# A change to a kernel

A Trainium2 kernel in raw Bass. Each change is traced through the code before it is run; then its result is given, and at the end why.

## The inputs

The reference program's inputs, by name, type and shape:

~~~text
L0_attn_hidden_states: float32 [4, 256, 512]
L0_attn_Wq: float32 [512, 512]
L0_attn_Wk: float32 [128, 512]
L0_attn_Wv: float32 [128, 512]
L0_attn_Wo: float32 [512, 512]
L0_ffn_w_gate: float32 [8, 170, 64]
L0_ffn_w_up: float32 [8, 170, 64]
L0_ffn_w_down: float32 [8, 64, 170]
L1_attn_Wq: float32 [512, 512]
L1_attn_Wk: float32 [512, 512]
L1_attn_Wv: float32 [512, 512]
L1_attn_Wo: float32 [512, 512]
L1_ffn_qweight: int32 [64, 512]
L1_ffn_qzeros: int32 [4, 64]
L1_ffn_scales: float16 [4, 512]
L1_ffn_g_idx: int32 [512]
L1_ffn_bias: float16 [512]
L2_attn_Wq: float32 [512, 512]
L2_attn_Wk: float32 [512, 128]
L2_attn_Wv: float32 [512, 128]
L2_attn_Wo: float32 [512, 512]
L2_ffn_w1: float32 [1792, 512]
L2_ffn_w1_scale: float32 [14, 4]
L2_ffn_w3: float32 [1792, 512]
L2_ffn_w3_scale: float32 [14, 4]
L2_ffn_w2: float32 [512, 1792]
L2_ffn_w2_scale: float32 [4, 14]
L3_attn_Wq: float32 [512, 512]
L3_attn_Wk: float32 [512, 128]
L3_attn_Wv: float32 [512, 128]
L3_attn_Wo: float32 [512, 512]
L3_ffn_U1: float32 [512, 128]
L3_ffn_V1: float32 [128, 2752]
L3_ffn_U2: float32 [1376, 128]
L3_ffn_V2: float32 [128, 512]
L3_ffn_b1: float32 [2752]
L3_ffn_b2: float32 [512]
~~~

## The kernel

This version passes the check below. Parts that the changes do not touch are left out, as marked.

~~~python
from contextlib import ExitStack
import concourse.bass as bass
import numpy as np
from concourse import mybir
F32 = mybir.dt.float32
F32R = mybir.dt.float32r
BF16 = mybir.dt.bfloat16
F16 = mybir.dt.float16
I32 = mybir.dt.int32
ALU = mybir.AluOpType
ACT = mybir.ActivationFunctionType
AX = mybir.AxisListType
P = 128
D = 512
KC = D // P
SEQS, SEQ = 4, 256
TILES = SEQS * SEQ // P
HEADS, HD = 32, 16
UNITS = 2 * SEQS
UH = 16
GROUPS = UH // 4
LEAD = GROUPS + 1
LAYERS = 4
GQA = [True, False, True, True]
CAUSAL = [True, False, True, True]
ROPE = [True, False, True, True]
# ... lines 27 to 58 left out
def ternary_pieces():
    pieces, gate_up, down, steps = [], [], [], []
    q = 0
    for j in range(HC0 + LAG[0]):
# ... lines 63 to 65 left out
        gate_up.append(len(pieces))
        if j >= LAG[0]:
            pieces.append((2, j - LAG[0]))
# ... lines 69 to 74 stand in the diff
    def __init__(self, nc, ctx, name, per_layer):
        self.sem = ctx.enter_context(nc.semaphore(name))
        self.per_layer = per_layer
    def at(self, layer, n):
        return self.sem, sum(self.per_layer[:layer]) + n
class Banks:
    def __init__(self, nc, ctx):
        self.ps = ctx.enter_context(nc.psum_tensor("bank", [P, 8, 512], F32))
        self.full = [ctx.enter_context(nc.semaphore(f"bank{i}_filled")) for i in range(8)]
        self.free = [ctx.enter_context(nc.semaphore(f"bank{i}_emptied")) for i in range(8)]
        self.uses = [0] * 8
        self.where = {}
        self.holder = [None] * 8
    def claim(self, key, bank, n=1):
        earlier = [self.emptied(k) for k in dict.fromkeys(self.holder[bank:bank + n]) if k is not None]
        self.where[key] = (bank, self.uses[bank], n)
        self.uses[bank] += 1
        self.holder[bank:bank + n] = [key] * n
        return self.tensor(key), earlier
    def tensor(self, key):
        bank, _, n = self.where[key]
        return self.ps[:, bank, :] if n == 1 else self.ps[:, bank:bank + n, :]
    def filled(self, key):
        bank, use, _ = self.where[key]
        return self.full[bank], use + 1
    def emptied(self, key):
        bank, use, _ = self.where[key]
        return self.free[bank], use + 1
    def fills(self, key):
        return self.full[self.where[key][0]]
    def empties(self, key):
        return self.free[self.where[key][0]]
def program(nc, a, out):
    ctx = ExitStack()
    with ctx:
        def sem(name):
            return ctx.enter_context(nc.semaphore(name))
# ... lines 112 to 114 left out
        def place(name, shape, dt, at=None):
# ... lines 116 to 128 left out
        def place_both(name, shape, at=None):
# ... lines 130 to 132 left out
        gate = place("gate", [P, TILES, D], F32)
        xn = [nc.alloc_sbuf_tensor_at(f"xn{i}", [P, D], F32, offset=names["gate"][0] + i * D * 4) for i in range(4)]
        ident = place("ident", [P, P], F32)
# ... lines 136 to 155 left out
        Wo_whole, Wo_lo = place_both("Wo_lo", [P, KC, D])
        Vflat_shared = [place(f"Vs{i}", [P, 2 * 5 * CELL + 32 - CELL], F32) for i in range(4)]
        whole_from = top[0]
        Wo_hi = place("Wo_hi", [P, KC, D], F32R)
# ... lines 160 to 201 left out
        A = [set_shared if shared_keys else set_whole for shared_keys in GQA]
        SBUF_END = 229344
        hidden_from = SBUF_END - (2 + 2 * HBUFS) * 512 * 4
        at = [hidden_from]
# ... lines 206 to 209 left out
        at = [shared]
# ... lines 211 to 221 left out
        at = [shared]
# ... lines 223 to 240 left out
        at = [shared]
# ... lines 242 to 251 left out
        at = [shared]
# ... lines 253 to 274 left out
        B = Banks(nc, ctx)
# ... lines 276 to 314 left out
        ctxT_high = mark("context_high", [TILES, 0, TILES, TILES])
# ... lines 316 to 325 left out
        x_done = mark("x_updated", [TILES] * 4)
# ... lines 327 to 334 left out
        def attention_weight_piece(p):
            return [W[:, p // 2] for W in ((Wqkv_hi, Wqkv_whole, Wqkv_lo) if p % 2 == 0 else (Wo_hi, Wo_whole, Wo_lo))]
        def key_slot(l, g, pl):
            return g // 2 if GQA[l] else 2 * g + pl
# ... lines 339 to 361 stand in the diff
                    ins.then_inc(B.fills(key), 1)
            def gate_up(l, e):
                n, j = divmod(e, HIDDEN_CHUNKS[l])
                tok = slice(n * 512, (n + 1) * 512)
                if l != 3 and j == 0:
                    pe.wait_ge(*B.emptied(("xT", l, 4 * n + 3)))
# ... lines 368 to 375 left out
                for which in range(2):
                    key = (("gate", "up")[which], l, n, j)
                    ps = claim(key, 2 * (e % 2) + which)
                    terms = []
# ... lines 380 to 387 left out
                    if l == 3:
                        w = W3_hi["V1"][:, which, j, :]
                        terms = [(w, PT_hi[:, n, :]), (w, PT_lo[:, n, :]), (W3_lo["V1"][:, which, j, :], PT_hi[:, n, :])]
                    for c, (lh, rh) in enumerate(terms):
                        ins = mm(ps[:], lh, rh, start=(c == 0), stop=(c == len(terms) - 1))
                    ins.then_inc(B.fills(key), 1)
            def down(l, e):
# ... lines 395 to 402 left out
                for t in range(4) if l != 3 else range(1):
                    tok = slice(t * P, (t + 1) * P)
                    if l == 3:
                        key, bank = ("low2", n), 4 + n
                        w = W3_hi["U2"][:, j, :]
                        terms = [(w, hh), (w, hl), (W3_lo["U2"][:, j, :], hh)]
                    else:
                        key, bank = ("out", l, 4 * n + t), 4 + t
                    if l == 0:
                        w = W0[2][:, j, :]
                        terms = [(hh[:, tok], w), (hl[:, tok], w)]
                    if l == 2:
                        w, wl = (y[e % W2BUFS][:, 2 * KC:3 * KC, :].rearrange("p n o -> p (n o)") for y in (W2_hi, W2_lo))
                        terms = [(hh[:, tok], w), (hh[:, tok], wl), (hl[:, tok], w)]
# ... lines 417 to 435 left out
            def low_rank_in(n):
# ... lines 437 to 441 left out
                for c in range(KC):
                    terms = [(W3_hi["U1"], xT_hi), (W3_hi["U1"], xT_lo), (W3_lo["U1"], xT_hi)]
# ... lines 444 to 453 left out
            def ffn(l):
                if l == 1:
                    pe.wait_ge(*deq.at(1, 12))
                    for c in range(KC):
                        for which, src in ((0, zf), (1, sf)):
                            key = ("group", c, which)
                            ps = claim(key, (2 * c + which) % 4)
                            mm(ps[:], onehot[:, c * P:(c + 1) * P], src[:], start=True, stop=True).then_inc(B.fills(key), 1)
                        if c == 1:
                            transposes(l, LATE_TILES, banks=(6, 7))
                    for t0 in (0, 4):
                        for c in range(KC):
                            for t in range(t0, t0 + 4):
                                key = ("out", l, t)
                                if c == 0:
                                    claim(key, 4 + t % 4)
                                    if t == t0:
                                        pe.wait_ge(*B.emptied(("xT", l, t0 + 3)))
# ... lines 472 to 477 left out
                                if c == KC - 1:
                                    mm(B.tensor(key), ones16[:], bias1[:], start=False, stop=True).then_inc(B.fills(key), 1)
# ... lines 480 to 499 left out
                for i, e in enumerate(range(2 * C - LAG[l], 2 * C)):
                    down(l, e)
                    if LAG[l] > 1:
                        project(l, *first[i], bank=(0, 1, 2)[i])
                for i in range(3 if LAG[l] > 1 else 2, 4):
# ... lines 505 to 511 stand in the diff
                        pe.wait_ge(*wqkv_low.at(l, KC))
                    else:
                        pe.wait_ge(att_in, 32 * (l + 1))
# ... lines 515 to 521 stand in the diff
                        if GQA[l]:
                            wh, wl = Wqkv_hi[:, c, hh, :], Wqkv_lo[:, c, hh, :]
                            xh, xl = xT_hi[:, c, tok], xT_lo[:, c, tok]
                            terms += [(xh, wh), (xh, wl), (xl, wh)]
                        else:
                            terms += [(xT_whole[:, c, tok], Wqkv1[:, c, hh, c0:c0 + width])]
# ... lines 528 to 541 stand in the diff
                                                  .rearrange("p h s -> p (h s)"), ident_r[:])
                    ins.then_inc(B.fills(key), 1)
# ... lines 544 to 559 stand in the diff
                        pe.wait_ge(*B.emptied(("qT", l, u, tau, g // 2)))
# ... lines 561 to 567 stand in the diff
                        ins = mm(ps[:, par, pl * nk:(pl + 1) * nk], A[l].qT[u % 2][r, 2 * g + pl, qb * P:(qb + 1) * P],
                                 A[l].kT[u % 2][r, key_slot(l, g, pl), 0:nk], start=(pl == 0),
                                 stop=(pl == 1 and not CAUSAL[l]))
                if CAUSAL[l]:
                    for j in range(2):
                        for par in range(2):
                            r = slice(64 * par, 64 * par + 64)
                            k0 = nk - P + 64 * j
                            dst = ps[:, par, 0:2 * nk].rearrange("p (h k) -> p h k", h=2)[:, :, k0:k0 + 64]
                            ins = mm(dst, cut_rows[r, j, :], cut_keys[r, j, :, :], start=False, stop=(j == 1))
# ... lines 578 to 595 stand in the diff
                        r = slice(64 * par, 64 * par + 64)
                        ins = mm(ps[:, par, pairs[0] * nq:pairs[1] * nq].rearrange("p (h q) -> p h q", h=n),
                                 A[l].kT[u % 2][r, key_slot(l, g, pairs[0]), kb * P:(kb + 1) * P],
                                 A[l].qT[u % 2][r, 2 * g + pairs[0]:2 * g + pairs[1], q0:SEQ], start=True, stop=True)
                ins.then_inc(B.fills(key), 1)
# ... lines 601 to 607 stand in the diff
                    pe.wait_ge(*B.emptied(("ST", l, u, g, 1)))
                for tau in range(2):
                    pe.wait_ge(*B.emptied(("qkv" if GQA[l] else "v", l, u, tau)))
                for kb in range(2):
                    q0 = kb * P if CAUSAL[l] else 0
                    for i in range(4):
                        kv = 2 * (i // 2) + g // 2 if GQA[l] else 8 * (i // 2) + 2 * g + i % 2
                        ins = mm(ps[32 * i:32 * i + 32, q0:SEQ], A[l].Vflat[u % 4][:, (kb * A[l].vh + kv) * CELL:(kb * A[l].vh + kv) * CELL + 32],
                                 A[l].probs[gi % 2][:, kb, i, q0:SEQ],
                                 start=(kb == 0), stop=(kb == 1))
# ... lines 618 to 702 stand in the diff
            weight_sum(1)
            transposes(0, (6, 7), banks=(4, 5, 6, 7))
# ... lines 705 to 708 left out
        def _(act):
            copy = ACT.Copy
            def empty(key, dst, src, func=copy, **kw):
                act.wait_ge(*B.filled(key))
                return nc.scalar.activation(dst, src, func, **kw)
            def split3(i):
                act.wait_ge(ffn_in[0], 16 * (1 + LOADS[1] + LOADS[3]))
                nc.scalar.activation(part3(W3_hi, i), part3(W3_whole, i), copy).then_inc(w_high.sem, 1)
            def transposes(l, tiles):
                for t in tiles:
                    key = ("xT", l, t)
                    act.wait_ge(*B.filled(key))
                    ps = B.tensor(key).rearrange("p (c t) -> p c t", c=KC)
                    tok = slice(t * P, (t + 1) * P)
                    if l == 1:
                        nc.scalar.activation(xT_whole[:, :, tok], ps, copy)
                        nc.scalar.activation(x1_hi[:, :, tok], ps, copy).then_inc(xT_high.sem, 1)
                    else:
                        nc.scalar.activation(xT_hi[:, :, tok], ps, copy).then_inc(xT_high.sem, 1)
# ... lines 728 to 732 left out
            def weights_high(e):
                act.wait_ge(*w_scaled.at(2, e + 1))
                nc.scalar.activation(W2_hi[e % W2BUFS][:], W2_whole[e % W2BUFS][:], copy).then_inc(w_high.sem, 1)
            def hidden(l, e):
                n, j = divmod(e, HIDDEN_CHUNKS[l])
                key = ("gate", l, n, j)
                act.wait_ge(*B.filled(key))
                if e >= 2:
                    act.wait_ge(*B.emptied(("up", l) + divmod(e - 2, HIDDEN_CHUNKS[l])))
# ... lines 742 to 814 left out
            def take_projection(l, u, tau):
                i = 2 * u + tau
                key = ("qkv", l, u, tau)
                ps = B.tensor(key)
                nqk = 20 if GQA[l] else 32
                act.wait_ge(*B.filled(key))
                if i >= 2 and GQA[l]:
                    act.wait_ge(*rope_part.at(l, 3 * (i - 1)))
                if i >= 2 and not GQA[l]:
                    act.wait_ge(*stack_lo.at(l, 2 * (i - 1)))
                ins = nc.scalar.activation(A[l].qk[i % 2][:, 0:nqk, :], ps[:, 0:nqk * HD].rearrange("p (h d) -> p h d", d=HD), copy)
                if GQA[l]:
                    nc.scalar.activation(A[l].V[u % 4][:, tau, 0:4, 0:HD], ps[:, 320:384].rearrange("p (h d) -> p h d", d=HD),
                                         copy).then_inc(B.empties(key), 1)
                else:
                    ins.then_inc(B.empties(key), 1)
                    key = ("v", l, u, tau)
                    act.wait_ge(*B.filled(key))
                    nc.scalar.activation(A[l].V[u % 4][:, tau, :, 0:HD],
                                         B.tensor(key)[:, 0:256].rearrange("p (h d) -> p h d", d=HD),
                                         copy).then_inc(B.empties(key), 1)
            def stack_high(l, u, tau):
# ... lines 837 to 840 left out
                else:
                    act.wait_ge(*B.emptied(("qkv", l, u, tau)))
# ... lines 843 to 846 left out
                if i >= 2:
                    pe_read = ("kT", l, u - 1, 1)
                    act.wait_ge(*B.filled(pe_read))
                dst = qs[:, :, 0:48].rearrange("p h (s d) -> p h s d", d=SPLIT)[:, :, 0:3:2, :]
                nc.scalar.activation(dst, src[:, 0:UH, :].unsqueeze(2).to_broadcast([P, UH, 2, HD]), copy).then_inc(stack_hi.sem, 1)
                nc.scalar.activation(ks[:, :, 0:32].rearrange("p n (s d) -> p n s d", d=SPLIT),
                                     src[:, UH:UH + n, :].unsqueeze(2).to_broadcast([P, n, 2, HD]), copy).then_inc(stack_hi.sem, 1)
            def take_stacks(l, u, half):
                for tau in range(2):
                    key = ("qT", l, u, tau, half)
                    act.wait_ge(*B.filled(key))
                    nc.scalar.activation(A[l].qT[u % 2][:, 4 * half:4 * half + 4, tau * P:(tau + 1) * P],
                                         B.tensor(key).rearrange("p (a t) -> p a t", a=4), copy).then_inc(B.empties(key), 1)
            def exponentials(l, u, g, kb):
                gi = GROUPS * u + g
                if gi >= 2:
                    act.wait_ge(*B.filled(("PV", l, gi - 2)))
                q0 = kb * P if CAUSAL[l] else 0
                nq = SEQ - q0
                key = ("ST", l, u, g, kb)
                act.wait_ge(*B.filled(key))
                nc.scalar.activation(A[l].probs[gi % 2][:, kb, :, q0:SEQ].rearrange("p (b h) q -> p b h q", b=2),
                                     B.tensor(key)[:, :, 0:2 * nq].rearrange("p b (h q) -> p b h q", h=2),
                                     ACT.Exp, scale=0.25).then_inc(B.empties(key), 1)
            def take_pv(l, gi):
# ... lines 872 to 883 stand in the diff
                    for tau in range(2):
                        take_projection(l, 0, tau)
                    for tau in range(2):
                        stack_high(l, 0, tau)
                for tau in range(2):
                    take_projection(l, 1, tau)
                for half in range(2):
# ... lines 891 to 916 stand in the diff
                    weights_high(0)
                    weights_high(1)
                if l + 1 == 3:
# ... lines 920 to 926 stand in the diff
            round_source(1)
            transposes(0, (6, 7))
# ... lines 929 to 932 left out
        def _(dve):
            v = nc.vector
            def row_statistics(l, b):
                for t in (2 * b, 2 * b + 1):
                    if l == 0:
                        dve.wait_ge(x_in[b], 16)
                    else:
                        dve.wait_ge(*x_done.at(l - 1, t + 1))
# ... lines 941 to 945 left out
                v.tensor_scalar(vareps[:, 2 * b:2 * b + 2], moments[:, 2 * b:2 * b + 2, 1], EPS, None,
                                ALU.add).then_inc(ln_var.sem, 1)
# ... lines 948 to 954 left out
            def transposed_low(l, b):
                for t in (2 * b, 2 * b + 1):
# ... lines 957 to 960 left out
                    v.tensor_tensor(xT_lo[:, :, tok], B.tensor(key).rearrange("p (c t) -> p c t", c=KC), high,
                                    ALU.subtract).then_inc(B.empties(key), 1)
            def scale_rows(l, b):
                dve.wait_ge(*ln_rstd.at(l, b + 1))
                for t in (2 * b, 2 * b + 1):
                    if t >= 4:
                        dve.wait_ge(*B.filled(("xT", l, t - 4)))
# ... lines 968 to 1066 left out
            def add_bias(n):
                for t in range(4 * n, 4 * n + 4):
# ... lines 1069 to 1072 left out
                    v.tensor_tensor(outb[t % 2][:], B.tensor(key), b2[:], ALU.add).then_inc(B.empties(key), 1)
            def ffn(l):
# ... lines 1075 to 1086 left out
                for e in range(2 * C):
# ... lines 1088 to 1090 left out
                    if l == 0 and e == 2:
                        dve.wait_ge(const_in, 16 * CONSTS)
                        v.tensor_copy(ident_r[:], ident[:]).then_inc(mask_set.sem, 1)
# ... lines 1094 to 1107 left out
                    if 0 <= p < 2 * KC and p % 2 == 0:
                        hi, whole, lo = attention_weight_piece(p)
                        dve.wait_ge(*att_high.at(l, p + 1))
                        v.tensor_tensor(lo, whole, hi.bitcast(F32), ALU.subtract).then_inc(wqkv_low.sem, 1)
                rope(l, 0, 0)
                if l == 3:
                    low_rank_low(3, ("low2", 1), ZT_hi[:, 1, :], ZT_lo[:, 1, :])
# ... lines 1115 to 1127 stand in the diff
                if i >= 2:
                    dve.wait_ge(*rope_done.at(l, i - 1))
                    dve.wait_ge(*stack_hi.at(l, HI * (i - 1)))
                    dve.wait_ge(*stack_lo.at(l, 2 * (i - 1)))
                src, tc, ts = A[l].qk[i % 2], A[l].rc[i % 2], A[l].rs[i % 2]
                half = HD // 2
                v.tensor_tensor(tc[:], src[:, 0:20, :], cosT[l][:, tau, :].unsqueeze(1).to_broadcast([P, 20, HD]),
                                ALU.mult).then_inc(rope_part.sem, 1)
                v.tensor_tensor(ts[:, :, 0:half], src[:, 0:20, half:HD],
                                sinT[l][:, tau, 0:half].unsqueeze(1).to_broadcast([P, 20, half]), ALU.mult).then_inc(rope_part.sem, 1)
                v.tensor_tensor(ts[:, :, half:HD], src[:, 0:20, 0:half],
                                sinT[l][:, tau, half:HD].unsqueeze(1).to_broadcast([P, 20, half]), ALU.mult).then_inc(rope_part.sem, 1)
                dve.wait_ge(*rope_part.at(l, 3 * (i + 1)))
                v.tensor_tensor(A[l].qkr[i % 2][:], tc[:], ts[:], ALU.add).then_inc(rope_done.sem, 1)
            def row_max(l, gi, qb):
                u, g = divmod(gi, GROUPS)
                nk = (qb + 1) * P if CAUSAL[l] else SEQ
                key = ("S", l, u, g, qb)
                dve.wait_ge(*B.filled(key))
                v.tensor_reduce(A[l].negmax[u % 2][:, qb, :].rearrange("p (b h) -> p b h", b=2)[:, :, 2 * g:2 * g + 2],
                                B.tensor(key)[:, :, 0:2 * nk].rearrange("p b (h k) -> p b h k", h=2),
                                AX.X, ALU.max, negate=True).then_inc(B.empties(key), 1)
            def take_key_stacks(l, u, half):
                key = ("kT", l, u, half)
                dve.wait_ge(*B.filled(key))
                n = A[l].kn // 2
                dst = A[l].kT[u % 2][:, n * half:n * half + n, :]
                if GQA[l]:
                    v.tensor_copy(dst[:, 0, :], B.tensor(key)[:, 0:SEQ]).then_inc(B.empties(key), 1)
                else:
                    v.tensor_copy(dst.rearrange("p s (t q) -> p t s q", t=2),
                                  B.tensor(key).rearrange("p t (s q) -> p t s q", s=n)).then_inc(B.empties(key), 1)
            def take_max(l, u):
                key = ("mT", l, u)
                dve.wait_ge(*B.filled(key))
                v.tensor_copy(A[l].negmaxT[u % 2][:], B.tensor(key)[0:UH, 0:SEQ]).then_inc(B.empties(key), 1)
            def context(l, gi):
                u, g = gi // GROUPS, gi % GROUPS
                b, hh = u // 2, u % 2
                key = ("ctx", l, gi)
                dve.wait_ge(*B.filled(key))
                ps = B.tensor(key)[:, 0:2 * P].rearrange("p (q i r) -> p q i r", q=2, i=4)
                if gi >= 2:
                    dve.wait_ge(*B.emptied(("ctx", l, gi - 2)))
                v.reciprocal(A[l].recip[gi % 2][:], ps[:, :, :, HD]).then_inc(rs_ready.sem, 1)
                dve.wait_ge(*rs_ready.at(l, gi + 1))
# ... lines 1174 to 1187 stand in the diff
                    for tau in range(2):
                        rope(l, 1, tau)
                for half in range(2):
                    take_key_stacks(l, 0, half)
                for gi in range(GROUPS):
                    for qb in range(2):
# ... lines 1194 to 1228 stand in the diff
                    scale_weights(0)
                    scale_weights(1)
                if l + 1 == 1:
                    unpack()
# ... lines 1233 to 1240 stand in the diff
            row_statistics(0, 0)
            row_statistics(0, 1)
            scale_rows(0, 0)
# ... lines 1244 to 1267 left out
        def _(pool):
# ... lines 1269 to 1273 left out
            def weights_low(l, i):
# ... lines 1275 to 1279 left out
                gp.tensor_tensor(lo, whole, hi.bitcast(F32), ALU.subtract).then_inc(w_low.sem, 1)
# ... lines 1281 to 1357 left out
        def _(sp):
# ... lines 1359 to 1421 left out
def layouts(inputs):
# ... lines 1423 to 1431 left out
    keys = np.zeros((64, 2, 2, 64), np.float32)
    keys[:] = np.where(r[None, :] > r[:, None], np.float32(NEG), np.float32(0))[:, None, None, :]
    keys[63, 1] = NEG
# ... lines 1435 to 1448 left out
    halves = np.concatenate([np.arange(0, HD, 2), np.arange(1, HD, 2)])
# ... lines 1450 to 1466 left out
    for name, key in (("Wg0", "w_gate"), ("Wu0", "w_up")):
# ... lines 1468 to 1516 left out
~~~

## The check

Each version is built for the chip and then run in the instruction-level simulator with its race detector on. The run must end, and the outputs must be finite and agree with the reference within bounds. A version can fail by a data race, a semaphore race, a deadlock, NaN or inf, wrong values, a read of memory that it has not written, or a refusal by the build. The simulator fills memory that was never written with NaN and refuses most reads of bytes that still belong to an earlier tile.

## Change 1, to the kernel above

~~~diff
--- before.py
+++ after.py
@@ -69,6 +69,22 @@
             down.append(len(pieces))
         steps.append(len(pieces))
     return pieces, gate_up, down, steps
+ROWS = [(4, 2), (0, 2)]
+COLS = [(2, 2), (6, 2)]
+QKV_BANK, CONTEXT_BANK, VALUES_BANK = 2, 4, 6
+KEYS_BANK = {True: (5, 1), False: (0, 2)}
+MAX_BANK = {True: 7, False: 5}
+OUT_BANK = {True: (1, 0), False: (7, 5)}
+def rows_turned(u, g):
+    if u % 2 == 1 or u == 0 or g < 2:
+        return []
+    if u == UNITS - 2:
+        return [(u // 2 - 1, 0), (u // 2 - 1, 1)] if g == 2 else []
+    return [(u // 2 - 1, g - 2)]
+def rows_projected(u, g):
+    if u == UNITS - 2:
+        return [(u // 2 - 1, 0), (u // 2 - 1, 1)] if g == 3 else []
+    return [(u // 2 - 1, g // 2)] if u % 2 == 1 and 1 < u < UNITS - 1 and g % 2 == 0 else []
 class AttentionBuffers:
     pass
 class Mark:
@@ -339,23 +355,19 @@
         block = ctx.enter_context(nc.Block())
         @block.tensor
         def _(pe):
-            ring = [4]
             mm = nc.tensor.matmul
-            def next_bank(n=1):
-                if n == 2:
-                    ring[0] += ring[0] % 2
-                bank = ring[0] % 8
-                ring[0] += n
-                return bank
+            passed = {}
             def claim(key, bank, n=1):
                 ps, earlier = B.claim(key, bank, n)
-                for emptied in earlier:
-                    pe.wait_ge(*emptied)
+                for emptied, value in earlier:
+                    if passed.get(emptied, 0) < value:
+                        pe.wait_ge(emptied, value)
+                        passed[emptied] = value
                 return ps
-            def transposes(l, tiles, banks=None):
+            def transposes(l, tiles, banks):
                 for t in tiles:
                     key = ("xT", l, t)
-                    ps = claim(key, next_bank() if banks is None else banks[t % len(banks)])
+                    ps = claim(key, banks[t % len(banks)])
                     pe.wait_ge(*xn_ready.at(l, t + 1))
                     for c in range(KC):
                         ins = nc.tensor.transpose(ps[:, c * P:(c + 1) * P], xn[t % 4][:, c * P:(c + 1) * P], ident[:])
@@ -505,7 +517,7 @@
                     project(l, *first[i], bank=(0, 1, 2, 3)[i])
                 if l == 3:
                     low_rank_out(1)
-            def project(l, u, tau, bank=None):
+            def project(l, u, tau, bank):
                 t, hh = 2 * (u // 2) + tau, u % 2
                 if u == 0 and tau == 0:
                     if GQA[l]:
@@ -515,7 +527,7 @@
                     pe.wait_ge(*mask_set.at(0, 3))
                 for key, c0, width in ([(("qkv", l, u, tau), 0, 384)] if GQA[l] else
                                        [(("qkv", l, u, tau), 0, 512), (("v", l, u, tau), 512, 256)]):
-                    ps = claim(key, next_bank() if bank is None else bank)
+                    ps = claim(key, bank + (key[0] == "v"))
                     terms = []
                     for c in range(KC):
                         tok = slice(t * P, (t + 1) * P)
@@ -528,14 +540,15 @@
                     for c, (lh, rh) in enumerate(terms):
                         ins = mm(ps[:, 0:width], lh, rh, start=(c == 0), stop=(c == len(terms) - 1))
                     ins.then_inc(B.fills(key), 1)
-            def turn_stacks(l, u, half):
+            def turn_stacks(l, u, half, bank=2, keys=None):
+                keys = keys or KEYS_BANK[GQA[l]]
                 for tau in range(2):
                     i = 2 * u + tau
                     pe.wait_ge(*pads.at(l, PADS[l]))
                     pe.wait_ge(*stack_hi.at(l, HI * (i + 1)))
                     pe.wait_ge(*stack_lo.at(l, 2 * (i + 1)))
                     key = ("qT", l, u, tau, half)
-                    ps = claim(key, next_bank())
+                    ps = claim(key, bank + tau)
                     for p in range(4):
                         ins = nc.tensor.transpose(ps[:, p * P:(p + 1) * P].bitcast(F32R),
                                                   A[l].qstack[tau][:, 8 * half + 2 * p:8 * half + 2 * p + 2, :]
@@ -544,16 +557,16 @@
                 n = A[l].kn // 2
                 key = ("kT", l, u, half)
                 if GQA[l]:
-                    ps = claim(key, next_bank())[:, 0:2 * P].rearrange("p (t q) -> p t q", t=2)
+                    ps = claim(key, *keys)[:, 0:2 * P].rearrange("p (t q) -> p t q", t=2)
                 else:
-                    ps = claim(key, next_bank(2), 2)
+                    ps = claim(key, *keys)
                 for tau in range(2):
                     for p in range(n):
                         ins = nc.tensor.transpose(ps[:, tau, p * P:(p + 1) * P].bitcast(F32R),
                                                   A[l].kstack[tau][:, n * half + p, :, :].rearrange("p h s -> p (h s)"),
                                                   ident_r[:])
                 ins.then_inc(B.fills(key), 1)
-            def scores_rows(l, gi, qb, bank):
+            def scores_rows(l, gi, qb, banks=None):
                 u, g = divmod(gi, GROUPS)
                 if g % 2 == 0 and qb == 0:
                     for tau in range(2):
@@ -561,7 +574,7 @@
                     pe.wait_ge(*B.emptied(("kT", l, u, g // 2)))
                 nk = (qb + 1) * P if CAUSAL[l] else SEQ
                 key = ("S", l, u, g, qb)
-                ps = claim(key, bank, 2)
+                ps = claim(key, *(banks or ROWS[qb]))
                 for pl in range(2):
                     for par in range(2):
                         r = slice(64 * par, 64 * par + 64)
@@ -578,18 +591,18 @@
                 ins.then_inc(B.fills(key), 1)
             def turn_max(l, u):
                 key = ("mT", l, u)
-                ps = claim(key, next_bank())
+                ps = claim(key, MAX_BANK[GQA[l]])
                 pe.wait_ge(*B.emptied(("S", l, u, GROUPS - 1, 1)))
                 for qb in range(2):
                     ins = nc.tensor.transpose(ps[0:UH, qb * P:(qb + 1) * P], A[l].negmax[u % 2][:, qb, :], ident[:])
                 ins.then_inc(B.fills(key), 1)
-            def scores_cols(l, u, g, kb, bank):
+            def scores_cols(l, u, g, kb):
                 if g == 0 and kb == 0:
                     pe.wait_ge(m_rows[u % 2], 32 * (4 * l + u // 2 + 1))
                 q0 = kb * P if CAUSAL[l] else 0
                 nq = SEQ - q0
                 key = ("ST", l, u, g, kb)
-                ps = claim(key, bank, 2)
+                ps = claim(key, *COLS[kb])
                 for pairs in ((0, 2),) if GQA[l] else ((0, 1), (1, 2)):
                     n = pairs[1] - pairs[0]
                     for par in range(2):
@@ -601,7 +614,7 @@
             def weigh_values(l, gi):
                 u, g = gi // GROUPS, gi % GROUPS
                 key = ("PV", l, gi)
-                ps = claim(key, next_bank())
+                ps = claim(key, VALUES_BANK)
                 if CAUSAL[l]:
                     pe.wait_ge(*causal_cut.at(l, 2 * (gi + 1)))
                 else:
@@ -618,85 +631,84 @@
                 ins.then_inc(B.fills(key), 1)
             def turn_context(l, gi):
                 key = ("ctx", l, gi)
-                ps = claim(key, next_bank())
+                ps = claim(key, CONTEXT_BANK)
                 pe.wait_ge(*B.emptied(("PV", l, gi)))
                 for qb in range(2):
                     ins = nc.tensor.transpose(ps[:, qb * P:(qb + 1) * P], A[l].pv[gi % 2][:, qb * P:(qb + 1) * P], ident[:])
                 ins.then_inc(B.fills(key), 1)
-            def turn_rows(l, b):
-                for tau in range(2):
-                    key = ("ctxT", l, b, tau)
-                    ps = claim(key, next_bank())
-                    pe.wait_ge(*B.emptied(("ctx", l, 8 * b + 7)))
-                    for c in range(KC):
-                        ins = nc.tensor.transpose(ps[:, c * P:(c + 1) * P], A[l].ctxr[b % 2][:, tau, c * P:(c + 1) * P], ident[:])
-                    ins.then_inc(B.fills(key), 1)
-            def project_out(l, b):
+            def turn_rows(l, b, tau):
+                key = ("ctxT", l, b, tau)
+                ps = claim(key, OUT_BANK[GQA[l]][tau])
+                pe.wait_ge(*B.emptied(("ctx", l, 8 * b + 7)))
+                for c in range(KC):
+                    ins = nc.tensor.transpose(ps[:, c * P:(c + 1) * P], A[l].ctxr[b % 2][:, tau, c * P:(c + 1) * P], ident[:])
+                ins.then_inc(B.fills(key), 1)
+            def project_out(l, b, tau):
                 if GQA[l] and b == 0:
                     pe.wait_ge(*wo_low.at(l, KC))
-                for tau in range(2):
-                    key = ("O", l, b, tau)
-                    ps = claim(key, next_bank())
-                    pe.wait_ge(*B.emptied(("ctxT", l, b, tau)))
-                    terms = []
-                    for c in range(KC):
-                        ch = A[l].ctxT[tau][:, c, :]
-                        if GQA[l]:
-                            wh, wl = Wo_hi[:, c, :], Wo_lo[:, c, :]
-                            terms += [(ch, wh), (ch, wl), (A[l].ctxT_lo[tau][:, c, :], wh)]
-                        else:
-                            terms += [(ch, Wo_whole[:, c, :])]
-                    for c, (lh, rh) in enumerate(terms):
-                        ins = mm(ps[:], lh, rh, start=(c == 0), stop=(c == len(terms) - 1))
-                    ins.then_inc(B.fills(key), 1)
+                key = ("O", l, b, tau)
+                ps = claim(key, OUT_BANK[GQA[l]][tau])
+                pe.wait_ge(*B.emptied(("ctxT", l, b, tau)))
+                terms = []
+                for c in range(KC):
+                    ch = A[l].ctxT[tau][:, c, :]
+                    if GQA[l]:
+                        wh, wl = Wo_hi[:, c, :], Wo_lo[:, c, :]
+                        terms += [(ch, wh), (ch, wl), (A[l].ctxT_lo[tau][:, c, :], wh)]
+                    else:
+                        terms += [(ch, Wo_whole[:, c, :])]
+                for c, (lh, rh) in enumerate(terms):
+                    ins = mm(ps[:], lh, rh, start=(c == 0), stop=(c == len(terms) - 1))
+                ins.then_inc(B.fills(key), 1)
             def attention(l):
                 if not GQA[l]:
                     for u in range(2):
                         for tau in range(2):
-                            project(l, u, tau)
-                for half in range(2):
-                    turn_stacks(l, 0, half)
-                project(l, 2, 0)
+                            project(l, u, tau, 2 * (2 * u + tau))
+                turn_stacks(l, 0, 0, bank=6, keys=(5, 1) if GQA[l] else (4, 2))
+                turn_stacks(l, 0, 1, bank=0, keys=(4, 1) if GQA[l] else (6, 2))
+                project(l, 2, 0, QKV_BANK)
                 for gi in range(GROUPS):
                     for qb in range(2):
-                        scores_rows(l, gi, qb, 2 * (2 * gi + qb) % 8)
+                        scores_rows(l, gi, qb, (ROWS[qb], COLS[1 - qb])[gi % 2])
+                project(l, 2, 1, QKV_BANK)
                 turn_stacks(l, 1, 0)
                 turn_max(l, 0)
                 for qb in range(2):
-                    scores_rows(l, GROUPS, qb, 4 * qb)
+                    scores_rows(l, GROUPS, qb)
                 for gi in range(GROUPS * UNITS):
                     u, g = divmod(gi, GROUPS)
                     ahead = gi + LEAD < GROUPS * UNITS
+                    scores_cols(l, u, g, 0)
+                    if ahead:
+                        scores_rows(l, gi + LEAD, 0)
+                        scores_rows(l, gi + LEAD, 1)
+                    scores_cols(l, u, g, 1)
                     if g == 0 and u + 1 < UNITS:
                         turn_stacks(l, u + 1, 1)
                     if g == 2 and u + 2 < UNITS:
                         turn_stacks(l, u + 2, 0)
-                    if g == 0 and u + 2 < UNITS:
-                        project(l, u + 2, 1)
-                    if g == 3 and u + 1 < UNITS:
+                    if g % 2 == 1 and u + 3 < UNITS:
+                        project(l, u + 3, g // 2, QKV_BANK)
+                    if gi >= 2:
+                        turn_context(l, gi - 2)
+                    for b, tau in rows_turned(u, g):
+                        turn_rows(l, b, tau)
+                    for b, tau in rows_projected(u, g):
+                        project_out(l, b, tau)
+                    if g == 2 and u + 1 < UNITS:
                         turn_max(l, u + 1)
-                    if g == 3 and u + 3 < UNITS:
-                        project(l, u + 3, 0)
-                    for part in range(2):
-                        if ahead:
-                            scores_rows(l, gi + LEAD, part, 4 * part)
-                        scores_cols(l, u, g, part, 4 * part + 2)
-                    ring[0] = 0
                     if gi >= 1:
                         weigh_values(l, gi - 1)
-                    if gi >= 2:
-                        turn_context(l, gi - 2)
-                    if u % 2 == 0 and u > 0 and g == 2:
-                        turn_rows(l, u // 2 - 1)
-                    if u % 2 == 0 and u > 0 and g == 3:
-                        project_out(l, u // 2 - 1)
                     if l + 1 < LAYERS and u == UNITS - 1 and g > 0:
-                        transposes(l + 1, (2 * g - 2, 2 * g - 1))
+                        transposes(l + 1, (2 * g - 2, 2 * g - 1), banks=(0, 1))
                 weigh_values(l, 31)
                 turn_context(l, 30)
                 turn_context(l, 31)
-                turn_rows(l, SEQS - 1)
-                project_out(l, SEQS - 1)
+                for tau in range(2):
+                    turn_rows(l, SEQS - 1, tau)
+                for tau in range(2):
+                    project_out(l, SEQS - 1, tau)
             pe.wait_ge(ident_in, 16)
             transposes(0, range(6), banks=(4, 5, 6, 7))
             weight_sum(0)
@@ -872,12 +884,11 @@
                 key = ("PV", l, gi)
                 act.wait_ge(*B.filled(key))
                 nc.scalar.activation(A[l].pv[gi % 2][:], B.tensor(key)[:, 0:SEQ], copy).then_inc(B.empties(key), 1)
-            def take_rows(l, b):
-                for tau in range(2):
-                    key = ("ctxT", l, b, tau)
-                    act.wait_ge(*B.filled(key))
-                    nc.scalar.activation(A[l].ctxT[tau][:].rearrange("p c t -> p (c t)"), B.tensor(key),
-                                         copy).then_inc(ctxT_high.sem if GQA[l] else B.empties(key), 1)
+            def take_rows(l, b, tau):
+                key = ("ctxT", l, b, tau)
+                act.wait_ge(*B.filled(key))
+                nc.scalar.activation(A[l].ctxT[tau][:].rearrange("p c t -> p (c t)"), B.tensor(key),
+                                     copy).then_inc(ctxT_high.sem if GQA[l] else B.empties(key), 1)
             def attention(l):
                 act.wait_ge(*(B.emptied(last_out[l]) if l != 3 else gate_ready.at(3, TILES)))
                 if not GQA[l]:
@@ -891,26 +902,25 @@
                     take_stacks(l, 0, half)
                 for tau in range(2):
                     stack_high(l, 1, tau)
-                take_projection(l, 2, 0)
+                for tau in range(2):
+                    take_projection(l, 2, tau)
                 take_stacks(l, 1, 0)
                 for gi in range(GROUPS * UNITS):
                     u, g = divmod(gi, GROUPS)
+                    exponentials(l, u, g, 0)
+                    exponentials(l, u, g, 1)
                     if g == 0 and u + 1 < UNITS:
                         take_stacks(l, u + 1, 1)
                     if g == 2 and u + 2 < UNITS:
                         take_stacks(l, u + 2, 0)
-                    if g == 0 and u + 2 < UNITS:
-                        take_projection(l, u + 2, 1)
-                    if g == 3 and u + 3 < UNITS:
-                        take_projection(l, u + 3, 0)
-                    exponentials(l, u, g, 0)
-                    exponentials(l, u, g, 1)
                     if g < 2 and u + 2 < UNITS:
                         stack_high(l, u + 2, g)
+                    if g % 2 == 1 and u + 3 < UNITS:
+                        take_projection(l, u + 3, g // 2)
+                    for b, tau in rows_turned(u, g):
+                        take_rows(l, b, tau)
                     if gi >= 1:
                         take_pv(l, gi - 1)
-                    if u % 2 == 0 and u > 0 and g == 2:
-                        take_rows(l, u // 2 - 1)
                     if l + 1 < LAYERS and u == UNITS - 1 and g > 0:
                         transposes(l + 1, (2 * g - 2, 2 * g - 1))
                 if l + 1 == 2:
@@ -920,7 +930,8 @@
                     split3(0)
                     split3(1)
                 take_pv(l, 31)
-                take_rows(l, SEQS - 1)
+                for tau in range(2):
+                    take_rows(l, SEQS - 1, tau)
             act.wait_ge(*ones_set.at(0, 3))
             transposes(0, range(6))
             round_source(0)
@@ -1115,13 +1126,12 @@
                 rope(l, 0, 1)
                 if l == 3:
                     add_bias(1)
-            def context_low(l, b):
-                for tau in range(2):
-                    key = ("ctxT", l, b, tau)
-                    dve.wait_ge(*ctxT_high.at(l, 2 * b + tau + 1))
-                    v.tensor_tensor(A[l].ctxT_lo[tau][:].rearrange("p c t -> p (c t)"), B.tensor(key),
-                                    A[l].ctxT[tau][:].bitcast(F32).rearrange("p c t -> p (c t)"),
-                                    ALU.subtract).then_inc(B.empties(key), 1)
+            def context_low(l, b, tau):
+                key = ("ctxT", l, b, tau)
+                dve.wait_ge(*ctxT_high.at(l, 2 * b + tau + 1))
+                v.tensor_tensor(A[l].ctxT_lo[tau][:].rearrange("p c t -> p (c t)"), B.tensor(key),
+                                A[l].ctxT[tau][:].bitcast(F32).rearrange("p c t -> p (c t)"),
+                                ALU.subtract).then_inc(B.empties(key), 1)
             def rope(l, u, tau):
                 i = 2 * u + tau
                 dve.wait_ge(*B.emptied(("qkv", l, u, tau)))
@@ -1174,14 +1184,13 @@
                 c0 = (UH * hh + 4 * g) * HD
                 v.tensor_tensor(A[l].ctxr[b % 2][:, :, c0:c0 + 4 * HD].rearrange("p q (i d) -> p q i d", i=4), ps[:, :, :, 0:HD],
                                 A[l].recip[gi % 2][:].unsqueeze(3).to_broadcast([P, 2, 4, HD]), ALU.mult).then_inc(B.empties(key), 1)
-            def residual(l, b):
-                for tau in range(2):
-                    t = 2 * b + tau
-                    key = ("O", l, b, tau)
-                    dve.wait_ge(*B.filled(key))
-                    v.tensor_tensor(A[l].ctxr[b % 2][:, tau, :], B.tensor(key), gate[:, t, :], ALU.mult).then_inc(B.empties(key), 1)
-                    dve.wait_ge(*B.emptied(key))
-                    v.tensor_tensor(x[:, t, :], x[:, t, :], A[l].ctxr[b % 2][:, tau, :], ALU.add).then_inc(x_done.sem, 1)
+            def residual(l, b, tau):
+                t = 2 * b + tau
+                key = ("O", l, b, tau)
+                dve.wait_ge(*B.filled(key))
+                v.tensor_tensor(A[l].ctxr[b % 2][:, tau, :], B.tensor(key), gate[:, t, :], ALU.mult).then_inc(B.empties(key), 1)
+                dve.wait_ge(*B.emptied(key))
+                v.tensor_tensor(x[:, t, :], x[:, t, :], A[l].ctxr[b % 2][:, tau, :], ALU.add).then_inc(x_done.sem, 1)
             def attention(l):
                 dve.wait_ge(*(B.emptied(last_out[l]) if l != 3 else gate_ready.at(3, TILES)))
                 if ROPE[l]:
@@ -1194,35 +1203,35 @@
                         row_max(l, gi, qb)
                 take_key_stacks(l, 1, 0)
                 take_max(l, 0)
+                if ROPE[l]:
+                    rope(l, 2, 0)
                 for qb in range(2):
                     row_max(l, GROUPS, qb)
-                if ROPE[l]:
-                    rope(l, 2, 0)
                 for gi in range(GROUPS * UNITS):
                     u, g = divmod(gi, GROUPS)
                     ahead = gi + LEAD < GROUPS * UNITS
                     if l + 1 < LAYERS and u == UNITS - 1 and g > 0:
                         scale_rows(l + 1, g - 1)
+                    if ahead:
+                        row_max(l, gi + LEAD, 0)
+                        row_max(l, gi + LEAD, 1)
                     if g == 0 and u + 1 < UNITS:
                         take_key_stacks(l, u + 1, 1)
                     if g == 2 and u + 2 < UNITS:
                         take_key_stacks(l, u + 2, 0)
-                    if g == 3 and u + 1 < UNITS:
+                    if gi >= 2:
+                        context(l, gi - 2)
+                    for b, tau in rows_turned(u, g):
+                        if GQA[l]:
+                            context_low(l, b, tau)
+                    for b, tau in rows_projected(u, g):
+                        residual(l, b, tau)
+                    if g == 2 and u + 1 < UNITS:
                         take_max(l, u + 1)
-                    if ahead:
-                        row_max(l, gi + LEAD, 0)
                     if ROPE[l] and g == 0 and u + 2 < UNITS:
                         rope(l, u + 2, 1)
                     if ROPE[l] and g == 3 and u + 3 < UNITS:
                         rope(l, u + 3, 0)
-                    if ahead:
-                        row_max(l, gi + LEAD, 1)
-                    if gi >= 2:
-                        context(l, gi - 2)
-                    if GQA[l] and u % 2 == 0 and u > 0 and g == 2:
-                        context_low(l, u // 2 - 1)
-                    if u % 2 == 0 and u > 0 and g == 3:
-                        residual(l, u // 2 - 1)
                     if l + 1 < LAYERS:
                         normalise_next(l + 1, gi)
                 if l + 1 == 2:
@@ -1233,8 +1242,10 @@
                 context(l, 30)
                 context(l, 31)
                 if GQA[l]:
-                    context_low(l, SEQS - 1)
-                residual(l, SEQS - 1)
+                    for tau in range(2):
+                        context_low(l, SEQS - 1, tau)
+                for tau in range(2):
+                    residual(l, SEQS - 1, tau)
             v.memset(ones[:], 1.0).then_inc(ones_set.sem, 1)
             v.memset(minus_half[:], -0.5).then_inc(ones_set.sem, 1)
             v.memset(rounder[:], ROUND).then_inc(ones_set.sem, 1)
~~~

### Trace

1. Hunks in order.
- Constants: ROWS on banks 4-5 and 0-1, COLS on 2-3 and 6-7, qkv 2, ctx 4, PV 6, kT 5 or 0-1, mT 7 or 5, ctxT/O (1,0) or (7,5); schedules `rows_turned`, `rows_projected`.
- `claim`: ring removed; `passed` skips waits already made.
- `project`: explicit bank, "v" on bank+1.
- `turn_stacks`, `scores_rows`, `turn_max`, `scores_cols`, `weigh_values`, `turn_context`: fixed banks.
- `turn_rows`, `project_out` per tau; PE `attention` reordered.
- ACT: `take_rows` per tau, exponentials first, projections at g=1,3.
- DVE: `context_low`, `residual` per tau, `take_max` at g=2, ropes last.

2. Can `passed` drop a needed wait? It skips only when PE already waited for the same semaphore at an equal or higher value, and no printed line lowers these semaphores. A two-bank key counts on its first bank, and each claim waits for every holder of its banks, so increments of `free[b]` stay in claim order.

3. Is every key claimed before PE asks about it? Trip gi issues rows for gi+5. Trip 0: unit 1, g=1, half 0, turned in the prologue. Trip 1: g=2 needs half 1, turned in trip 0. Trip 3: unit 2, g=0, turned in trip 2. `turn_max(l, u + 1)` at g=2 waits for S(u+1,3,1), group 4u+7 = gi+5, claimed earlier in that trip; for u=6 that is 31, still `ahead`. `turn_rows` b=0 in trip 10 waits for ctx 7, turned in trip 9; b=2 in trip 26 waits for ctx 23, turned in trip 25.

4. Coverage. `rows_turned`: (0,0) trip 10, (0,1) 11, (1,0) 18, (1,1) 19, (2,0) and (2,1) 26. `rows_projected`: (0,0) 12, (0,1) 14, (1,0) 20, (1,1) 22, b=2 both in 27. b=3 follows the loop. The order 2b+tau is kept, so `ctxT_high.at(l, 2 * b + tau + 1)` and `x_done` count as before. Projections: unit 2 in the prologue, units 3 to 7 at u=0..4. All 16 are taken by ACT.

5. Prologue, layer 1. Projections fill banks 0-7 in pairs. `turn_stacks(l, 0, 0, bank=6, keys=(4, 2))` needs (1,0) and (1,1) emptied; ACT takes both before `take_stacks(l, 0, half)`, needing only `stack_lo` of unit 0. Half 1 uses 0,1 and keys 6-7, freed by `take_stacks(0,0)`. Project (2,0) takes 2,3. Rows alternate 4-5, 0-1, then 6-7, 2-3. The claim of 2-3 needs `take_projection(2,0)`, which needs `stack_lo` 6, behind `stack_high(1,0)`, which needs kT(0,1) filled, already issued. Project (2,1) follows S(0,3,1). `turn_stacks(l, 1, 0)` on 2,3 needs (2,1) emptied, and ACT takes it just before `take_stacks(l, 1, 0)`. No cycle forms.

6. Prologue, GQA. `take_projection(2,1)`, i=5, waits `rope_part` 12, the rope of (1,1), the second rope in DVE's attention. `rope(l, 2, 0)` needs qkv(2,0) emptied and stacks of (1,0), all earlier than mT. Banks 4-7 are held by FFN keys and bank 2 by `first[2]`; their emptying lines are partly left out.

7. One trip: does each engine empty in PE's fill order? PE fills ST0, S0, S1, ST1, qT, kT, qkv, ctx, ctxT, O, mT, PV, xT. ACT reads ST0, ST1, qT, qkv, ctxT, PV, xT. DVE reads S0, S1, kT, ctx, ctxT, O, mT, xT. Both are subsequences. Reuse inside a trip: bank 2 ST0 then qT or qkv; 4 S0 then ctx; 6 ST1 then PV; layer 1 trip 14 bank 5 holds S0, O(0,1), mT(4), and DVE runs `residual` before `take_max`; trip 26 bank 5 holds ctxT(2,1) then mT(7), and `take_rows` needs only the fill. Side waits point backwards: `exponentials` needs PV(gi-2), filled in trip gi-1; `stack_high(u+2,1)` at g=1 needs the rope at DVE's g=0.

8. `qk[i % 2]`. (u+3,0) at g=1 overwrites (u+2,0): the wait `rope_part.at(l, 3 * (i - 1))` is met by the rope at g=3 of unit u-1, or `stack_lo` after `stack_high` at g=0. (u+3,1) at g=3 follows the rope at g=0 and the stack at g=1. The pool's lines are left out.

9. `V[u % 4]`. `take_projection(u+3, 0)` at g=1 now overwrites V of unit u-1 two trips earlier. Its last reader, `weigh_values(4u-1)`, is issued at the end of trip 4u, and the projection in trip 4u+1. The Trainium skill, "PSUM — Partial Sum Buffer", states that matmuls start and complete in program order, and `act.wait_ge(*B.filled(key))` waits on the projection's last matmul. The overwrite is ordered behind the read.

10. `qT`, `kT`. Half 0 of unit u+2, written at g=2, was last read by `scores_cols(u,1,1)`; half 1 of u+1 at g=0 by `scores_cols(u-1,3,1)`. Both precede the transposes whose fill the copies wait for. `negmax[u % 2]` is rewritten from trip 4u+3, behind S filled, after `turn_max(u)`. `negmaxT` of u-1 is rewritten behind mT filled, after PE's `m_rows` wait for u-1; the DMA lines are left out.

11. `pv`, `ctxr`, `ctxT`. `take_pv(gi-1)` overwrites what `turn_context(gi-3)` read one trip before. `residual(0,1)` uses `ctxr[0]` in trip 14; `context(16)` first rewrites it in trip 18 on DVE, after its waits on later DVE increments. `ctxT[1]` is read in trip 14 and rewritten in 19 behind a later fill. `xn` aliases gate tiles 0-3, last read in trip 22; `scale_rows` first writes in trip 29.

12. Tail. xT tiles take banks 0,1 in trips 29-31, as the ring gave 2,3 each trip. GQA `turn_rows(3, tau)` needs xT 5 and 4 emptied. In the old order O(3,1) fell on bank 2, held by xT 4, so that tile was emptied before `residual`; no printed line stands between `context_low` and `residual`, and `transposed_low` handles tiles 4 and 5 in one call. That dependency is met ahead of `context_low`.

13. Residuals for b=0,1 come up to three trips later, and `row_statistics` waits for `x_done` on DVE itself. `normalise_next` is left out, so its trips cannot be read; b=2 keeps trip 27, ahead of `scale_rows`.

14. Weighing. No new space, operand type or engine is introduced, the orders of step 7 agree, and each reused buffer has a closing wait. The riskiest new access is the earlier write of `V[(u+3) % 4]`, closed by `act.wait_ge(*B.filled(key))` in `take_projection`. The remaining doubt is a deadlock in unprinted lines (steps 6, 8, 13). The version is expected to pass.

Verdict before the run: it passes the check (chance of passing: 72 in 100).

### Result

The version passed the check.

## Why change 1 passed

A near version failed with a data race:

~~~text
PsumBankConflict: PSUM bank conflict (core 0): DVE READ(bank) and the earlier PE WRITE(bank) both use PSUM bank 7, partitions 0-31, and nothing orders them: the earlier instruction is PE instruction #631 and engine DVE is only synchronized with PE instructions through #621.
Prior Instruction I-984 :  PE Matmult out=[dt.float32r@bank_set+3968:[[4096, 128], [1, 128]]] in=[dt.float32r@ident_r_56_set:[[128, 128], [1, 128]], dt.float32r@kstacks1_90_set+128:[[256, 128], [1, 128]]] start_tensor_calc=True stop_tensor_calc=True is_transpose=True tile_size=(128, 128) tile_position=(0, 0)  update:S[bank7b_filled]++1
[cut]
~~~

From that version to this one (the hunks that bear on the fault; 13 others are left out):

~~~diff
--- before.py
+++ after.py
@@ -97,28 +97,24 @@
     def __init__(self, nc, ctx):
         self.ps = ctx.enter_context(nc.psum_tensor("bank", [P, 8, 512], F32))
-        halves = [(i, side) for i in range(8) for side in range(2)]
-        self.full = {h: ctx.enter_context(nc.semaphore("bank%d%s_filled" % (h[0], "ab"[h[1]]))) for h in halves}
-        self.free = {h: ctx.enter_context(nc.semaphore("bank%d%s_emptied" % (h[0], "ab"[h[1]]))) for h in halves}
-        self.uses = dict.fromkeys(halves, 0)
-        self.holder = dict.fromkeys(halves)
+        self.full = [ctx.enter_context(nc.semaphore(f"bank{i}_filled")) for i in range(8)]
+        self.free = [ctx.enter_context(nc.semaphore(f"bank{i}_emptied")) for i in range(8)]
+        self.uses = [0] * 8
         self.where = {}
-    def claim(self, key, bank, n=1, side=None):
-        halves = [(i, j) for i in range(bank, bank + n) for j in range(2) if side in (None, j)]
-        earlier = [self.emptied(k) for k in dict.fromkeys(self.holder[h] for h in halves) if k is not None]
-        self.where[key] = (halves[0], self.uses[halves[0]], n, side)
-        self.uses[halves[0]] += 1
-        for h in halves:
-            self.holder[h] = key
+        self.holder = [None] * 8
+    def claim(self, key, bank, n=1):
+        earlier = [self.emptied(k) for k in dict.fromkeys(self.holder[bank:bank + n]) if k is not None]
+        self.where[key] = (bank, self.uses[bank], n)
+        self.uses[bank] += 1
+        self.holder[bank:bank + n] = [key] * n
         return self.tensor(key), earlier
     def tensor(self, key):
-        (bank, _), _, n, side = self.where[key]
-        cols = slice(0, 512) if side is None else slice(256 * side, 256 * side + 256)
-        return self.ps[:, bank, cols] if n == 1 else self.ps[:, bank:bank + n, cols]
+        bank, _, n = self.where[key]
+        return self.ps[:, bank, :] if n == 1 else self.ps[:, bank:bank + n, :]
     def filled(self, key):
-        half, use = self.where[key][0:2]
-        return self.full[half], use + 1
+        bank, use, _ = self.where[key]
+        return self.full[bank], use + 1
     def emptied(self, key):
-        half, use = self.where[key][0:2]
-        return self.free[half], use + 1
+        bank, use, _ = self.where[key]
+        return self.free[bank], use + 1
     def fills(self, key):
         return self.full[self.where[key][0]]
@@ -545,5 +541,6 @@
                         ins = mm(ps[:, 0:width], lh, rh, start=(c == 0), stop=(c == len(terms) - 1))
                     ins.then_inc(B.fills(key), 1)
-            def turn_stacks(l, u, half, bank=2):
+            def turn_stacks(l, u, half, bank=2, keys=None):
+                keys = keys or KEYS_BANK[GQA[l]]
                 for tau in range(2):
                     i = 2 * u + tau
@@ -561,7 +558,7 @@
                 key = ("kT", l, u, half)
                 if GQA[l]:
-                    ps = claim(key, 7, side=(half if bank == 2 else 1))[:, 0:2 * P].rearrange("p (t q) -> p t q", t=2)
+                    ps = claim(key, *keys)[:, 0:2 * P].rearrange("p (t q) -> p t q", t=2)
                 else:
-                    ps = claim(key, 4 if bank == 2 else 6, 2)
+                    ps = claim(key, *keys)
                 for tau in range(2):
                     for p in range(n):
@@ -665,33 +662,27 @@
                 ins.then_inc(B.fills(key), 1)
             def attention(l):
-                qkv_bank = 7 if GQA[l] else 2
                 if not GQA[l]:
                     for u in range(2):
                         for tau in range(2):
-                            project(l, u, tau, 2 * (u + tau) % 8)
-                turn_stacks(l, 0, 0)
-                turn_stacks(l, 0, 1, bank=0)
-                project(l, 2, 0, qkv_bank)
+                            project(l, u, tau, 2 * (2 * u + tau))
+                turn_stacks(l, 0, 0, bank=6, keys=(5, 1) if GQA[l] else (4, 2))
+                turn_stacks(l, 0, 1, bank=0, keys=(4, 1) if GQA[l] else (6, 2))
+                project(l, 2, 0, QKV_BANK)
                 for gi in range(GROUPS):
                     for qb in range(2):
-                        scores_rows(l, gi, qb, (("rows0", "rows1"), ("cols1", "cols0"))[gi % 2][qb])
-                project(l, 2, 1, qkv_bank)
+                        scores_rows(l, gi, qb, (ROWS[qb], COLS[1 - qb])[gi % 2])
+                project(l, 2, 1, QKV_BANK)
                 turn_stacks(l, 1, 0)
                 turn_max(l, 0)
                 for qb in range(2):
-                    scores_rows(l, GROUPS, qb, ("rows0", "rows1")[qb])
+                    scores_rows(l, GROUPS, qb)
                 for gi in range(GROUPS * UNITS):
                     u, g = divmod(gi, GROUPS)
                     ahead = gi + LEAD < GROUPS * UNITS
-                    if GQA[l] and ahead:
-                        scores_rows(l, gi + LEAD, 0, "rows0")
                     scores_cols(l, u, g, 0)
-                    if not GQA[l] and ahead:
-                        scores_rows(l, gi + LEAD, 0, "rows0")
                     if ahead:
-                        scores_rows(l, gi + LEAD, 1, "rows1")
+                        scores_rows(l, gi + LEAD, 0)
+                        scores_rows(l, gi + LEAD, 1)
                     scores_cols(l, u, g, 1)
-                    if GQA[l] and gi >= 2:
-                        turn_context(l, gi - 2)
                     if g == 0 and u + 1 < UNITS:
                         turn_stacks(l, u + 1, 1)
~~~

The likeliest break was the fixed PSUM map, where several keys now share a bank. It holds because `Banks.claim` tracks whole banks (`self.holder[bank:bank + n] = [key] * n`), so PE waits until every earlier holder is emptied. The GQA prologue also puts its two key halves in different banks, `keys=(5, 1)` and `(4, 1)`.

The near version tracked half banks. `claim(key, 7, side=(half if bank == 2 else 1))` put kT half 0 in columns 0-255 of bank 7 and half 1 in columns 256-511, with no wait between them. The write I-984 starts at 3968 = 7 × 512 + 384, reads `kstacks1` and increments `bank7b_filled`, which fits half 1, tau 1. The message does not name the read. It is likely `take_key_stacks` for half 0: DVE is synchronized through #621, ten instructions before #631, matching eight qT and two kT transposes.

The rule comes from the Trainium skill, "PSUM — Partial Sum Buffer", which states that two engines collide in one bank and quadrant even on disjoint columns. The message names bank 7 and partitions 0-31, and does not give the columns of the read. Neither version was run on a chip.

The trace in hindsight. Step 2 decided it: "each claim waits for every holder of its banks", supported by the order match in step 7. Step 14 named the `V` overwrite as riskiest and never stated the per-bank collision rule. Step 6 skipped the GQA key banks 5 and 4, the claims on which the near version raced. Steps 4 (GQA unit 0), 6, 8, 10, 12 and 13 rested on left-out lines. The pass settles the deadlock doubt of steps 6, 8 and 13 for the simulator only.

To carry over. When PSUM keys are given fixed banks in raw Bass, list every holder of each bank, prologue included, and check that a PE write waits for the readers of the whole bank and quadrant. Disjoint columns with separate semaphores do not keep two engines apart.
